# Repacking attention score and row-maximum operands into two 64-partition row groups, with ones rows placed by DMA and the FFN hidden halves in their own buffer

A Trainium2 kernel in raw Bass, reviewed for correctness before it was run.

## The reference

~~~python
import numpy as np
import jax
import jax.numpy as jnp
def _softmax(x, axis=-1):
    return jax.nn.softmax(x, axis=axis)
def _gelu(x):
    return jax.nn.gelu(x, approximate=True)
def _silu(x):
    return jax.nn.silu(x)
def _sigmoid(x):
    return jax.nn.sigmoid(x)
def _layernorm(x, axis=-1, eps=1e-05):
    m = jnp.mean(x, axis=axis, keepdims=True)
    v = jnp.var(x, axis=axis, keepdims=True)
    return (x - m) / jnp.sqrt(v + eps)
def _scatter_add(tgt, idx, src, axis=0):
    return tgt.at[idx].add(src)
def _segment_sum(src, seg, n):
    return jax.ops.segment_sum(src, seg, n)
kernel_name = 'mk_flamingo_gated_d1_seqx_r8_948102'
def setup_inputs(seed: int=0):
    np.random.seed(seed)
    _w = jnp.asarray
    def _rec_inputs():
        import jax
        import jax.numpy as jnp
        _rk = jax.random.key(seed)
        x = -0.0002928 + 1 * jax.random.normal(jax.random.fold_in(_rk, 1), (16, 256, 128), jnp.float32)
        _lenS = 256 - jax.random.randint(jax.random.fold_in(_rk, 7), (16,), 0, max(1, 256 // 4) + 1, jnp.int32)
        _lenS2 = 1601 - jax.random.randint(jax.random.fold_in(_rk, 8), (16,), 0, max(1, 1601 // 4) + 1, jnp.int32)
        _ctx_1024P = jax.random.normal(jax.random.fold_in(_rk, 11), (16, 16, 128), jnp.float32)
        _ctx_1024c = jax.random.dirichlet(jax.random.fold_in(_rk, 511), 0.3 * jnp.ones((16,), jnp.float32), (16, 1601))
        _ctx_1024t = jnp.einsum('bsk,bkd->bsd', _ctx_1024c, _ctx_1024P)
        _ctx_1024t = _ctx_1024t * jax.lax.rsqrt(jnp.mean(jnp.square(_ctx_1024t)) + 1e-12) * 0.953939
        ctx_1024 = -1.39393e-06 + 0.999914 * (_ctx_1024t + 0.3 * jax.random.normal(jax.random.fold_in(_rk, 611), (16, 1601, 128), jnp.float32))
        _g = jax.random.normal(jax.random.fold_in(_rk, 9001), (2, 1), jnp.float32)
        _g = jnp.sign(_g) * jnp.maximum(jnp.abs(_g), 1.0) + (_g == 0) * 1.0
        g_xattn = _g[0]
        g_ffn = _g[1]
        return (x, ctx_1024, g_xattn, g_ffn)
    x, ctx_1024, g_xattn, g_ffn = _rec_inputs()
    def _L0_xattn_setup():
        import jax, jax.numpy as jnp
        import numpy as np
        SCALE = 0.125
        key = jax.random.key(seed)
        ks = jax.random.split(key, 7)
        B, N, Dq, Dkv, H = (2, 256, 128, 128, 16)
        Dh = Dq // H
        return {'q': jax.random.normal(ks[0], (B, N, Dq), dtype=jnp.float32), 'k': jax.random.normal(ks[1], (B, N, Dkv), dtype=jnp.float32), 'v': jax.random.normal(ks[2], (B, N, Dkv), dtype=jnp.float32), 'Wq': jax.random.normal(ks[3], (H, Dq, Dh), dtype=jnp.float32) * 0.02, 'Wk': jax.random.normal(ks[4], (H, Dkv, Dh), dtype=jnp.float32) * 0.02, 'Wv': jax.random.normal(ks[5], (H, Dkv, Dh), dtype=jnp.float32) * 0.02, 'Wo': jax.random.normal(ks[6], (Dq, Dq), dtype=jnp.float32) * 0.02}
    _L0_xattn_all = _L0_xattn_setup()
    _L0_xattn_in = {k: v for k, v in _L0_xattn_all.items() if k in ('Wq', 'Wk', 'Wv', 'Wo')}
    del _L0_xattn_all
    def _L0_ffn_setup():
        import jax, jax.numpy as jnp
        import numpy as np
        N_EMBD = 128
        NUM_EXPERTS = 8
        TOP_K = 2
        def new_gelu(x):
            c = jnp.sqrt(2.0 / jnp.pi).astype(x.dtype)
            return 0.5 * x * (1.0 + jnp.tanh(c * (x + 0.044715 * x ** 3)))
        key = jax.random.key(seed)
        ks = jax.random.split(key, 6)
        C, E, H = (N_EMBD, NUM_EXPERTS, 4 * N_EMBD)
        x = jax.random.normal(ks[0], (4, 256, C), dtype=jnp.float32)
        router_w = 0.02 * jax.random.normal(ks[1], (E, C), dtype=jnp.float32)
        w1 = 0.02 * jax.random.normal(ks[2], (E, H, C), dtype=jnp.float32)
        b1 = jnp.zeros((E, H), dtype=jnp.float32)
        w2 = 0.02 * jax.random.normal(ks[3], (E, C, H), dtype=jnp.float32)
        b2 = jnp.zeros((E, C), dtype=jnp.float32)
        return {'x': x, 'router_w': router_w, 'w1': w1, 'b1': b1, 'w2': w2, 'b2': b2}
    _L0_ffn_all = _L0_ffn_setup()
    _L0_ffn_in = {k: v for k, v in _L0_ffn_all.items() if k in ('router_w', 'w1', 'b1', 'w2', 'b2')}
    del _L0_ffn_all
    return {'x': x, 'ctx_1024': ctx_1024, 'g_xattn': g_xattn, 'g_ffn': g_ffn, 'L0_xattn_Wq': _L0_xattn_in['Wq'], 'L0_xattn_Wk': _L0_xattn_in['Wk'], 'L0_xattn_Wv': _L0_xattn_in['Wv'], 'L0_xattn_Wo': _L0_xattn_in['Wo'], 'L0_ffn_router_w': _L0_ffn_in['router_w'], 'L0_ffn_w1': _L0_ffn_in['w1'], 'L0_ffn_b1': _L0_ffn_in['b1'], 'L0_ffn_w2': _L0_ffn_in['w2'], 'L0_ffn_b2': _L0_ffn_in['b2']}
def reference(x, ctx_1024, g_xattn, g_ffn, L0_xattn_Wq, L0_xattn_Wk, L0_xattn_Wv, L0_xattn_Wo, L0_ffn_router_w, L0_ffn_w1, L0_ffn_b1, L0_ffn_w2, L0_ffn_b2):
    import jax
    import jax.numpy as jnp
    def _L0_xattn_ref(q, k, v, Wq, Wk, Wv, Wo):
        import jax, jax.numpy as jnp
        import numpy as np
        SCALE = 0.125
        qh = jnp.einsum('bnd,hde->bhne', q, Wq)
        kh = jnp.einsum('bmd,hde->bhme', k, Wk)
        vh = jnp.einsum('bmd,hde->bhme', v, Wv)
        scores = jnp.einsum('bhne,bhme->bhnm', qh, kh) * SCALE
        att = jax.nn.softmax(scores, axis=-1)
        out_h = jnp.einsum('bhnm,bhme->bhne', att, vh)
        B, H, N, Dh = out_h.shape
        concat = out_h.transpose(0, 2, 1, 3).reshape(B, N, H * Dh)
        return jnp.einsum('bnd,od->bno', concat, Wo)
    def _L0_ffn_ref(x, router_w, w1, b1, w2, b2):
        import jax, jax.numpy as jnp
        import numpy as np
        N_EMBD = 128
        NUM_EXPERTS = 8
        TOP_K = 2
        def new_gelu(x):
            c = jnp.sqrt(2.0 / jnp.pi).astype(x.dtype)
            return 0.5 * x * (1.0 + jnp.tanh(c * (x + 0.044715 * x ** 3)))
        B, T, C = x.shape
        E = router_w.shape[0]
        x_flat = x.reshape(B * T, C)
        router_logits = x_flat @ router_w.T
        router_probs = jax.nn.softmax(router_logits, axis=-1)
        top_k_probs, top_k_idx = jax.lax.top_k(router_probs, TOP_K)
        top_k_probs = top_k_probs / (top_k_probs.sum(axis=-1, keepdims=True) + 1e-08)
        cw = (jax.nn.one_hot(top_k_idx, E, dtype=x.dtype) * top_k_probs[..., None]).sum(axis=1)
        output = jnp.zeros_like(x_flat)
        for e in range(E):
            h = new_gelu(x_flat @ w1[e].T + b1[e])
            out_e = h @ w2[e].T + b2[e]
            output = output + cw[:, e:e + 1] * out_e
        return output.reshape(B, T, C)
    x = x + jnp.tanh(g_xattn[0]) * _L0_xattn_ref(_layernorm(x, axis=-1), ctx_1024, ctx_1024, L0_xattn_Wq, L0_xattn_Wk, L0_xattn_Wv, L0_xattn_Wo)
    x = x + jnp.tanh(g_ffn[0]) * _L0_ffn_ref(_layernorm(x, axis=-1), L0_ffn_router_w, L0_ffn_w1, L0_ffn_b1, L0_ffn_w2, L0_ffn_b2)
    return x
_drawn_inputs = setup_inputs
def setup_inputs(seed=0):
    import zlib
    import numpy as np
    out = dict(_drawn_inputs(seed))
    spreads = {'L0_ffn_b1': (0.0, 0.491), 'L0_ffn_b2': (0.0, 0.1)}
    factors = {'ctx_1024': 2.91, 'L0_xattn_Wq': 8.0, 'L0_xattn_Wk': 8.0}
    for name, (base, spread) in spreads.items():
        noise = np.random.default_rng([zlib.crc32(name.encode()), seed]).standard_normal(out[name].shape)
        drawn = base * np.exp(spread * noise) if base else spread * noise
        out[name] = jnp.asarray(drawn.astype(out[name].dtype))
    for name, factor in factors.items():
        out[name] = (out[name] * factor).astype(out[name].dtype)
    return out
~~~

## The kernel before

This version passed the check below.

Parts that the change does not touch are left out, as marked.

~~~python
from contextlib import ExitStack
import concourse.bass as bass
import numpy as np
from concourse import mybir
F32 = mybir.dt.float32
F32R = mybir.dt.float32r
I32 = mybir.dt.int32
ALU = mybir.AluOpType
ACT = mybir.ActivationFunctionType
AX = mybir.AxisListType
B, N, D = 16, 256, 128
M = 1601
H, DH = 16, 8
NE, HID = 8, 512
P = 128
SCALE = 0.125
LN_EPS = 1e-5
TOPK_EPS = 1e-8
NT = N // P
TILES = B * NT
HG = 4
NG = H // HG
GROUPS = B * NG
KT = -(-M // P)
UNITS = NG * KT
WIN = 402
WSTART = [0, 400, 800, M - WIN]
NW = len(WSTART)
NMX = HG * NT * NW
KCH = [(0, 401), (401, 400), (801, 400), (1201, 400)]
NK = len(KCH)
VCH = [(0, 4), (4, 4), (8, 4), (12, 1)]
NV = len(VCH)
VC = DH + 1
VW = VC * (H - 1) + 32
PARTS = 3
MAXROW = PARTS * HG * DH
SCORE_ROWS = MAXROW + 2
LAG = 3
AHEAD = KT + 7
ST_BUFS = 3
MX_BUFS = 3
PT_BUFS = 8
BLK = 512
NBLK = B * N // BLK
BT = BLK // P
HC = HID // P
CHUNKS = NBLK * NE * HC
RING = 4
HP_BUFS = 3
HLAG = 3
CWB = 3
K_PART, Q_PART = (0, 1, 0), (0, 0, 1)
GUESS = float(0x5F3759DF)
NEWTON = 3
N_W, N_W2 = 4, 6
N_INIT = 1 + NE
EARLY = 4
W_AT = {36: 0, 39: 1, 42: 2, 45: 3}
K_AT = {14: 0, 16: 1, 18: 2, 20: 3}
PK_AT = {23: 0, 24: 1, 36: 2, 49: 3}
V_AT = {28: 0, 30: 1, 32: 2, 34: 3}
SLOTS = GROUPS * NMX // B
def key_rows(kt):
    return min(P, M - kt * P)
def windows(v):
    out = []
    for G, kt in (divmod(v, KT), divmod(v + 1, KT)):
        if G < GROUPS:
            out += [(G, m) for m in range(kt * NMX // KT, (kt + 1) * NMX // KT)]
    return out
def fifth(ws, n):
    return [w for i, w in enumerate(ws) if i * 5 // len(ws) == n]
def norm_order():
# ... lines 75 to 82 left out
def build(nc, x, ctxT, gates, wq, wk, wv, woT, rwT, w1T, b1T, w2T, b2T, ident, ehots, out):
    norm_no = norm_order()
    norms = sorted(norm_no, key=norm_no.get)
    ctx = ExitStack()
    with ctx:
        def sb(name, shape, dt=F32):
            return ctx.enter_context(nc.sbuf_tensor(name, shape, dt))
        def sem(name):
            return ctx.enter_context(nc.semaphore(name))
        def carve(flat, sizes):
            at, parts = 0, []
            for n in sizes:
                parts.append(flat[:, at:at + n])
                at += n
            return parts
        x_sb = sb("x_sb", [P, TILES, D])
        xn2T = sb("xn2T", [P, B * N])
        kpack = sb("kpack", [P, 2, NG, M], F32R)
        khl = sb("khl", [P, 2, M], F32R)
        qmask = sb("qmask", [P, 2, NG, HG, N], F32R)
        qhl = sb("qhl", [P, 2, N], F32R)
        arena = sb("arena", [P, 2 * M + 2 * KT * VW + PT_BUFS * BLK])
        ctx_f, vaug_f, pt_f = carve(arena, [2 * M, 2 * KT * VW, PT_BUFS * BLK])
        ctx_sb = ctx_f.rearrange("p (k m) -> p k m", k=2)
        vaug = vaug_f.rearrange("p (k t w) -> p k t w", k=2, t=KT)
        pt = pt_f.rearrange("p (k n) -> p k n", k=PT_BUFS)
        hf, cwb, yt, acc = carve(arena, [RING * BLK, CWB * BLK, 2 * BLK, 2 * BLK])
        hf, cwb, yt, acc = (v.rearrange("p (k n) -> p k n", n=BLK) for v in (hf, cwb, yt, acc))
        halves = kpack[:, :, :, :].rearrange("p a g m -> p a (g m)")
        def weights(n, ex):
            at = (ex % EARLY * 3 + n) * HID
            return halves[:, ex // EARLY, at:at + HID]
        w2l, hh, hl = carve(qmask[:, :, :, :, :].rearrange("p a g j n -> p (a g j n)"),
                            [NE * HID, RING * BLK, RING * BLK])
        hh, hl = (v.rearrange("p (k n) -> p k n", n=BLK) for v in (hh, hl))
        xh, xl, cwT = carve(khl[:, :, :].rearrange("p s m -> p (s m)"), [2 * BLK] * 3)
        xh, xl, cwT = (v.rearrange("p (k n) -> p k n", n=BLK) for v in (xh, xl, cwT))
        wq_sb, wk_sb, wv_sb, wo_sb = (sb(n, [P, D]) for n in ("wq_sb", "wk_sb", "wv_sb", "wo_sb"))
        id_sb = sb("id_sb", [P, P])
        rw_sb = sb("rw_sb", [P, NE])
        wraw = sb("wraw", [P, 2, 2, HID])
        b1_sb = sb("b1_sb", [P, NE * HC])
        b2_sb = sb("b2_sb", [P, NE])
        gate = sb("gate", [P, 2])
        tgate = sb("tgate", [P, 2])
        xn = sb("xn", [P, NT, D])
        xnT = sb("xnT", [P, N])
        pv_sb = sb("pv_sb", [P, 2, BLK])
        conc = sb("conc", [P, NT, NG, HG, DH])
        concT = sb("concT", [P, N])
        rden = sb("rden", [P, NT * H // 2])
        mx = sb("mx", [P, NT * HG, NW])
        nmx = sb("nmx", [P, NT * HG])
        mxhl = sb("mxhl", [P, NT, 2, HG], F32R)
        mxT = sb("mxT", [2 * HG, N], F32R)
        bst = sb("bst", [P, NT, 6])
        stat = sb("stat", [P, NT, 2])
# ... lines 140 to 142 left out
        tmp = sb("tmp", [P, NT])
        lg = sb("lg", [P, TILES, NE])
        cw = sb("cw", [P, NT, NE])
        cwhl = sb("cwhl", [P, TILES, 2, NE], F32R)
        eq = sb("eq", [P, NT, NE])
        oh1 = sb("oh1", [P, NT, NE])
        top = sb("top", [P, 4, NT])
        rank = sb("rank", [P, NE])
        ehot_f = sb("ehot_f", [2 * NE, NE])
        ehot = sb("ehot", [2 * NE, NE, P], F32R)
        bank = [ctx.enter_context(nc.psum_tensor(f"bank{i}", [P, BLK], F32)) for i in range(8)]
        st, mxp, pv, misc = bank[0:ST_BUFS], bank[3:3 + MX_BUFS], bank[6], bank[7]
        hp, spread, turn, yp = bank[0:HP_BUFS], bank[3], bank[4], bank[5:7]
        s_w, s_w2, s_x0, s_x = sem("s_w"), sem("s_w2"), sem("s_x0"), sem("s_x")
        s_ctx = [sem("s_ctx0"), sem("s_ctx1")]
        s_wraw = [sem("s_wraw0"), sem("s_wraw1")]
        s_fill, s_init, s_tanh = sem("s_fill"), sem("s_init"), sem("s_tanh")
        s_pool, s_dve = sem("s_pool"), sem("s_dve")
        s_seed, s_xn, s_xp, s_xnT, s_lp, s_x2T = (
            sem(n) for n in ("s_seed", "s_xn", "s_xp", "s_xnT", "s_lp", "s_x2T"))
        s_qp, s_qhi, s_qlo, s_kp, s_khi, s_klo, s_vp, s_v = (
            sem(n) for n in ("s_qp", "s_qhi", "s_qlo", "s_kp", "s_khi", "s_klo", "s_vp", "s_v"))
        s_qd = [[sem(f"s_qd{i}{g}") for g in range(NG)] for i in range(2)]
        s_kd = [[sem(f"s_kd{i}{g}") for g in range(NG)] for i in range(2)]
        s_mxp, s_red, s_mxhl, s_mtp, s_mxT = (
            sem(n) for n in ("s_mxp", "s_red", "s_mxhl", "s_mtp", "s_mxT"))
        s_mxd = [sem("s_mxd0"), sem("s_mxd1")]
        s_st, s_exp, s_pv, s_pvs = sem("s_st"), sem("s_exp"), sem("s_pv"), sem("s_pvs")
        s_f1p, s_conc, s_f2p, s_concT, s_f3p, s_res = (
            sem(n) for n in ("s_f1p", "s_conc", "s_f2p", "s_concT", "s_f3p", "s_res"))
        s_rp, s_lgt, s_lg, s_pe, s_cw = (sem(n) for n in ("s_rp", "s_lgt", "s_lg", "s_pe", "s_cw"))
        s_wh, s_wl, s_xh, s_xl, s_hp, s_hg, s_hh, s_hl, s_f2 = (
            sem(n) for n in ("s_wh", "s_wl", "s_xh", "s_xl", "s_hp", "s_hg", "s_hh", "s_hl", "s_f2"))
        s_cwp, s_cwT, s_cbp, s_cb, s_yt, s_acc, s_tp, s_o, s_out = (
            sem(n) for n in ("s_cwp", "s_cwT", "s_cbp", "s_cb", "s_yt", "s_acc", "s_tp", "s_o",
                             "s_out"))
        block = ctx.enter_context(nc.Block())
        @block.sync
        def _(eng):
# ... lines 182 to 184 left out
            eng.dma_start(ctx_sb[:, 0, :], ctxT[0]).then_inc(s_ctx[0], 16)
            eng.dma_start(id_sb[:, :], ident).then_inc(s_w, 16)
            eng.dma_start(wq_sb[:, :], wq).then_inc(s_w, 16)
            eng.dma_start(wv_sb[:, :], wv).then_inc(s_w, 16)
            eng.dma_start(x_sb[:, NT:TILES, :], xs[:, NT:TILES, :]).then_inc(s_x, 16)
            eng.dma_start(wo_sb[:, :], woT).then_inc(s_w2, 16)
            eng.dma_start(rw_sb[:, :], rwT).then_inc(s_w2, 16)
            eng.dma_start(b1_sb[:, :], b1T).then_inc(s_w2, 16)
            eng.dma_start(b2_sb[:, :], b2T).then_inc(s_w2, 16)
            eng.dma_start(gate[:, :], gates.partition_broadcast(P)).then_inc(s_w2, 16)
            eng.dma_start(ehot_f[:, :], ehots).then_inc(s_w2, 16)
            eng.dma_start(ctx_sb[:, 1, :], ctxT[1]).then_inc(s_ctx[1], 16)
            def pack(b, g):
                if g == 0:
                    eng.wait_ge(s_klo, NK * (b + 1))
                    if b > 1:
                        eng.wait_ge(s_st, 2 * UNITS * (b - 1))
                for part in range(PARTS):
                    r = part * HG * DH
                    eng.dma_start(kpack[r:r + HG * DH, b % 2, g, :].bitcast(F32),
                                  khl[g * HG * DH:(g + 1) * HG * DH, K_PART[part], :]
                                  .bitcast(F32)).then_inc(s_kd[b % 2][g], 16)
                if g == 0:
                    if b < 2:
                        eng.wait_ge(s_fill, b + 1)
                    eng.wait_ge(s_qlo, b + 1)
                for part in range(PARTS):
                    for j in range(HG):
                        h, r = g * HG + j, (part * HG + j) * DH
                        eng.dma_start(qmask[r:r + DH, b % 2, g, j, :].bitcast(F32),
                                      qhl[h * DH:(h + 1) * DH, Q_PART[part], :]
                                      .bitcast(F32)).then_inc(s_qd[b % 2][g], 16)
            def place_maxima(G):
                b, g = divmod(G, NG)
                eng.wait_ge(s_mxT, G + 1)
                for i in range(2):
                    eng.dma_start(qmask[MAXROW + i:MAXROW + i + 1, b % 2, g, :, :].bitcast(F32),
                                  mxT[i * HG:(i + 1) * HG, :].bitcast(F32)
                                  ).then_inc(s_mxd[G % 2], 16)
            def load_expert(ex):
                eng.dma_start(wraw[:, ex % 2, 0, :], w1T[:, ex * HID:(ex + 1) * HID]
                              ).then_inc(s_wraw[ex % 2], 16)
                eng.dma_start(wraw[:, ex % 2, 1, :], w2T[:, ex * HID:(ex + 1) * HID]
                              ).then_inc(s_wraw[ex % 2], 16)
            def load_context(b):
                if b + 2 < B:
                    eng.wait_ge(s_v, NV * (b + 1))
                    eng.dma_start(ctx_sb[:, b % 2, :], ctxT[b + 2]).then_inc(s_ctx[b % 2], 16)
            pack(0, 0)
            pack(0, 1)
            load_context(0)
            load_expert(0)
            load_expert(1)
            place_maxima(0)
            pack(0, 2)
            pack(0, 3)
            for u in range(B * UNITS):
                b, r = divmod(u, UNITS)
                G = u // KT
                if u % KT == 9 and G + 1 < GROUPS:
                    place_maxima(G + 1)
                if b + 1 < B and r in PK_AT:
                    pack(b + 1, PK_AT[r])
                if b + 1 < B and r == 34:
                    load_context(b + 1)
                if b == B - 1 and r in W_AT:
# ... lines 251 to 265 left out
        def _(eng):
# ... lines 267 to 279 left out
                    eng.wait_ge(s_pool, steps + 4)
                    steps += 4
            def norm(kind, b):
                i = norm_no[kind, b]
                eng.wait_ge(s_seed, i + 1)
                finish_root()
                if i > 0:
                    k, before = norms[i - 1]
                    eng.wait_ge(s_xp if k == "X" else s_lp, before + 1)
                for t in range(NT):
                    eng.tensor_scalar(xn[:, t, :], x_sb[:, b * NT + t, :], stat[:, t, 0:1],
                                      rstd[:, t:t + 1], ALU.subtract, ALU.mult).then_inc(s_xn, 1)
            eng.memset(qmask[:, 0, :, :, :].bitcast(F32), 0.0).then_inc(s_fill, 1)
            eng.wait_ge(s_fill, 1)
            norm("X", 0)
            eng.memset(qmask[:, 1, :, :, :].bitcast(F32), 0.0).then_inc(s_fill, 1)
            eng.wait_ge(s_fill, 2)
            eng.memset(kpack[MAXROW:P, :, :, :].bitcast(F32), 1.0).then_inc(s_fill, 1)
            eng.wait_ge(s_fill, 3)
            for b in range(B):
                if b + 1 < B:
                    norm("X", b + 1)
                if b > 0:
                    norm("L", b - 1)
            for g in range(NG):
                eng.wait_ge(s_kd[(B - 1) % 2][g], 16 * PARTS * ((B - 1) // 2 + 1))
            eng.wait_ge(s_x2T, BT // NT)
            eng.tensor_copy(xh[:, 0, :], xn2T[:, 0:BLK]).then_inc(s_xh, 1)
            eng.wait_ge(s_st, 2 * UNITS * (B - 1))
            for ex in range(EARLY):
                eng.wait_ge(s_wraw[ex % 2], 32 * (ex // 2 + 1))
                eng.tensor_copy(weights(0, ex), wraw[:, ex % 2, 0, :])
                eng.tensor_copy(weights(2, ex), wraw[:, ex % 2, 1, :]).then_inc(s_wh, 1)
            norm("L", B - 1)
            added = 0
            for i in range(NBLK * NE):
                k, ex = divmod(i, NE)
                eng.wait_ge(s_yt, i + 1)
                if ex > 0:
                    if added:
                        eng.wait_ge(s_acc, added)
                    eng.tensor_tensor(acc[:, k % 2, :], acc[:, k % 2, :], yt[:, i % 2, :],
                                      ALU.add).then_inc(s_acc, 1)
                    added += 1
        @block.tensor
        def _(eng):
            windows_done = 0
            misc_free = None
            def scores(u, p):
                b, r = divmod(u, UNITS)
                g, kt = divmod(r, KT)
                G, c, n = b * NG + g, 2 * u + p, key_rows(kt)
                if c == 0:
                    eng.wait_ge(s_fill, 3)
                if kt == 0 and p == 0:
                    eng.wait_ge(s_mxd[G % 2], 32 * (G // 2 + 1))
                if c >= ST_BUFS:
                    eng.wait_ge(s_exp, c - ST_BUFS + 1)
                eng.matmul(st[c % ST_BUFS][0:n, :],
                           kpack[0:SCORE_ROWS, b % 2, g, kt * P:kt * P + n],
                           qmask[0:SCORE_ROWS, b % 2, g, 2 * p:2 * p + 2, :],
                           start=True, stop=True).then_inc(s_st, 1)
            def maximum(G, m):
                nonlocal windows_done
                b, g = divmod(G, NG)
                tj, w = divmod(m, NW)
                t, j = divmod(tj, HG)
                if m == 0:
                    eng.wait_ge(s_qd[b % 2][g], 16 * PARTS * HG * (b // 2 + 1))
                    eng.wait_ge(s_kd[b % 2][g], 16 * PARTS * (b // 2 + 1))
                if windows_done >= MX_BUFS:
                    eng.wait_ge(s_red, windows_done - MX_BUFS + 1)
                eng.matmul(mxp[windows_done % MX_BUFS][:, 0:WIN],
                           qmask[0:MAXROW, b % 2, g, j, t * P:(t + 1) * P],
                           kpack[0:MAXROW, b % 2, g, WSTART[w]:WSTART[w] + WIN],
                           start=True, stop=True).then_inc(s_mxp, 1)
                windows_done += 1
            def weighted(u):
                b, r = divmod(u, UNITS)
                g, kt = divmod(r, KT)
                n = key_rows(kt)
                if r == 0:
                    eng.wait_ge(s_v, NV * (b + 1))
                if kt == 0 and u > 0:
                    eng.wait_ge(s_pvs, b * NG + g)
                for j in range(HG):
                    if j % 2 == 0:
                        eng.wait_ge(s_exp, 2 * u + j // 2 + 1)
                    h = g * HG + j
                    ins = eng.matmul(
                        pv[32 * j:32 * j + 32, (g % 2) * N:(g % 2 + 1) * N],
                        vaug[0:n, b % 2, kt, VC * h:VC * h + 32],
                        pt[0:n, (2 * u + j // 2) % PT_BUFS, (j % 2) * N:(j % 2 + 1) * N],
                        start=(kt == 0), stop=(kt == KT - 1), tile_position=(0, 32 * j))
                ins.then_inc(s_pv, 1)
            def turn_maxima(G):
# ... lines 376 to 379 left out
                for t in range(NT):
                    ins = eng.transpose(
                        misc[0:2 * HG, t * P:(t + 1) * P],
                        mxhl[:, t, :, :].rearrange("p s j -> p (s j)").bitcast(F32), id_sb[:, :])
                ins.then_inc(s_mtp, 1)
# ... lines 385 to 424 left out
            def turn_heads(b, i):
                nonlocal misc_free
                eng.wait_ge(*misc_free)
                eng.wait_ge(s_pvs, b * NG + 2 * i + 2)
                for q in range(2 * NT):
                    at = q % NT * 2 + q // NT
                    ins = eng.transpose(misc[:, at * P:(at + 1) * P],
                                        pv_sb[:, i, q * P:(q + 1) * P], id_sb[:, :])
                ins.then_inc(s_f1p, 1)
# ... lines 434 to 477 left out
            for u in range(B * UNITS):
                b, r = divmod(u, UNITS)
                G = u // KT
                if u % 2 == 0:
# ... lines 482 to 523 left out
            eng.wait_ge(s_exp, 2 * B * UNITS)
            eng.wait_ge(s_red, windows_done)
            eng.wait_ge(s_pvs, GROUPS)
            def weight_rows(k):
# ... lines 528 to 538 left out
            def spread_weights(i):
                k, ex = divmod(i, NE)
                if ex == 0:
                    eng.wait_ge(s_cwT, k + 1)
# ... lines 543 to 553 left out
            for q in range(CHUNKS + HLAG + 2 * HC):
                i, c = divmod(q, HC)
                if q < CHUNKS:
                    k, ex = divmod(i, NE)
                    w = slice(c * P, (c + 1) * P)
                    w1h, w1l = weights(0, ex)[:, w], weights(1, ex)[:, w]
# ... lines 560 to 572 left out
                if 0 <= f < CHUNKS:
                    i2, c2 = divmod(f, HC)
                    ex2 = i2 % NE
                    w2h_c = weights(2, ex2)[:, c2 * P:(c2 + 1) * P]
                    w2l_c = w2l[:, (ex2 * HC + c2) * P:(ex2 * HC + c2 + 1) * P]
                    eng.wait_ge(s_hl, f + 1)
                    if c2 == 0 and i2 > 1:
                        eng.wait_ge(s_yt, i2 - 1)
                    y = yp[i2 % 2][:, :]
                    eng.matmul(y, w2h_c, hh[:, f % RING, :], start=(c2 == 0), stop=False)
                    eng.matmul(y, w2h_c, hl[:, f % RING, :], start=False, stop=False)
                    eng.matmul(y, w2l_c, hh[:, f % RING, :], start=False, stop=(c2 == HC - 1)
                               ).then_inc(s_f2, 1)
                i3, c3 = divmod(q - 2 * HC + 1, HC)
                if c3 == 0 and 0 <= i3 < NBLK * NE:
                    if i3 == 0:
                        weight_rows(0)
                    spread_weights(i3)
                if c3 == 2 and i3 >= 0:
                    k3, e3 = divmod(i3, NE)
                    if e3 == 5 and k3 + 1 < NBLK:
                        weight_rows(k3 + 1)
# ... lines 595 to 608 left out
        def _(eng):
# ... lines 610 to 616 left out
            def copy_weighted(G):
                b, g = divmod(G, NG)
                eng.wait_ge(s_pv, KT * (G + 1))
                if b > 0:
                    eng.wait_ge(s_f1p, 2 * (b - 1) + g // 2 + 1)
                cols = slice(g % 2 * N, (g % 2 + 1) * N)
                eng.activation(pv_sb[:, g // 2, cols], pv[:, cols], ACT.Copy).then_inc(s_pvs, 1)
            def copy_rows(b):
                eng.wait_ge(s_xp, b + 1)
                eng.activation(xnT[:, :], misc[:, 0:N], ACT.Copy).then_inc(s_xnT, 1)
            def high_queries(b):
                eng.wait_ge(s_qp, b + 1)
                if b > 0:
                    for g in range(NG):
                        eng.wait_ge(s_qd[(b - 1) % 2][g], 16 * PARTS * HG * ((b - 1) // 2 + 1))
                eng.activation(qhl[:, 0, :], misc[:, 0:N], ACT.Copy).then_inc(s_qhi, 1)
            def high_keys(b, c):
                k0, kn = KCH[c]
                eng.wait_ge(s_kp, NK * b + c + 1)
                if b > 0 and c == 0:
                    for g in range(NG):
                        eng.wait_ge(s_kd[(b - 1) % 2][g], 16 * PARTS * ((b - 1) // 2 + 1))
                src = misc if b > 0 else bank[c]
                eng.activation(khl[:, 0, k0:k0 + kn], src[:, 0:kn], ACT.Copy).then_inc(s_khi, 1)
            def copy_values(b, c):
                t0, tn = VCH[c]
                n = key_rows(t0 + tn - 1)
                eng.wait_ge(s_vp, NV * b + c + 1)
                if b > 1 and c == 0:
                    eng.wait_ge(s_pv, UNITS * (b - 1))
                if b == 0 and c == 0:
                    eng.wait_ge(s_init, N_INIT)
                eng.activation(
                    vaug[0:n, b % 2, t0:t0 + tn, 0:VC * H]
                    .rearrange("p t (h c) -> p t h c", c=VC)[:, :, :, 0:DH],
                    misc[0:n, 0:tn * D].rearrange("p (t h e) -> p t h e", t=tn, e=DH),
                    ACT.Copy).then_inc(s_v, 1)
            def copy_maxima(G):
                eng.wait_ge(s_mtp, G + 1)
                if G > 0:
                    eng.wait_ge(s_mxd[(G - 1) % 2], 32 * ((G - 1) // 2 + 1))
                eng.activation(mxT[:, :], misc[0:2 * HG, 0:N], ACT.Copy).then_inc(s_mxT, 1)
            def copy_concat(b):
                eng.wait_ge(s_f2p, b + 1)
                eng.activation(concT[:, :], misc[:, 0:N], ACT.Copy).then_inc(s_concT, 1)
            def copy_tokens(b):
                eng.wait_ge(s_lp, b + 1)
                eng.activation(xn2T[:, b * N:(b + 1) * N], misc[:, 0:N], ACT.Copy
                               ).then_inc(s_x2T, 1)
            def exp_logits(b):
                l_b = lg[:, b * NT:(b + 1) * NT, :]
                eng.wait_ge(s_lg, b + 1)
                eng.activation(l_b, l_b, ACT.Exp).then_inc(s_pe, 1)
            for c in range(NK):
                high_keys(0, c)
            copy_rows(0)
            high_queries(0)
            for c in range(NV):
                copy_values(0, c)
            copy_maxima(0)
            for u in range(B * UNITS):
                b, r = divmod(u, UNITS)
                G = u // KT
                ended = u >= LAG and (u - LAG) % KT == KT - 1
# ... lines 681 to 709 left out
            for q in range(CHUNKS + 2 * HC):
                i, c = divmod(q, HC)
                k, ex = divmod(i, NE)
                if q < CHUNKS:
                    eng.wait_ge(s_hp, q + 1)
                    if q >= RING:
                        eng.wait_ge(s_hl, q - RING + 1)
                    eng.activation(hf[:, q % RING, :], hp[q % HP_BUFS][:, :], ACT.Gelu_apprx_tanh,
                                   bias=b1_sb[:, ex * HC + c:ex * HC + c + 1]).then_inc(s_hg, 1)
                    if q % 2 == 0:
                        eng.wait_ge(s_hg, q + 1)
                        if q >= RING:
                            eng.wait_ge(s_f2, q - RING + 1)
                        eng.activation(hh[:, q % RING, :], hf[:, q % RING, :], ACT.Copy
                                       ).then_inc(s_hh, 1)
                    if c == 0 and k == 0 and EARLY <= ex + 1 < NE:
# ... lines 726 to 729 left out
                    if c == 1 and ex == NE - 1 and k + 1 < NBLK:
                        if k > 0:
                            eng.wait_ge(s_hp, HC * NE * k)
                        eng.activation(xh[:, (k + 1) % 2, :], xn2T[:, (k + 1) * BLK:(k + 2) * BLK],
                                       ACT.Copy).then_inc(s_xh, 1)
                i3, c3 = divmod(q - 2 * HC + 1, HC)
                if c3 == 0 and 0 <= i3 < NBLK * NE:
                    if i3 == 0:
# ... lines 738 to 744 left out
                if c3 == 2 and i3 >= 0:
                    k3, e3 = divmod(i3, NE)
                    if e3 == 5 and k3 + 1 < NBLK:
                        eng.wait_ge(s_cwp, k3 + 2)
# ... lines 749 to 759 left out
        def _(eng):
            windows_done = 0
            own = 0
            ranks = rank[:, :].unsqueeze(1).to_broadcast([P, NT, NE])
            p1, p2, den, key = (top[:, n, :] for n in range(4))
            one, two = oh1[:, :, :], cw[:, :, :]
            def per_tile(ap):
                return ap.unsqueeze(2).to_broadcast([P, NT, NE])
            def norm_step(kind, b, n):
                nonlocal own
# ... lines 770 to 863 left out
                if n == 0:
                    eng.tensor_copy(mxhl[:, :, 0, :], neg).then_inc(s_dve, 1)
                    own += 1
                else:
                    eng.tensor_tensor(mxhl[:, :, 1, :], neg, mxhl[:, :, 0, :].bitcast(F32),
                                      ALU.subtract).then_inc(s_mxhl, 1)
            def small(b, w):
                if w < 5 and b + 1 < B:
                    norm_step("X", b + 1, w)
                elif 34 <= w < 39 and b > 0:
                    norm_step("L", b - 1, w - 34)
                elif 68 <= w < 70 and b > 0:
                    logit_step(b - 1, w - 68)
                elif 80 <= w < 104 and b > 0:
                    routing_step(b - 1, w - 80)
            def maximum(G, m):
                nonlocal windows_done, own
                tj, w = divmod(m, NW)
                eng.wait_ge(s_mxp, windows_done + 1)
                if m == 0 and G > 0:
                    eng.wait_ge(s_dve, own)
                eng.tensor_reduce(mx[:, tj, w:w + 1], mxp[windows_done % MX_BUFS][:, 0:WIN],
                                  AX.X, ALU.max).then_inc(s_red, 1)
                windows_done += 1
                if G > 0 and m < 2:
                    split_step(m)
                if m == NMX - 1:
                    eng.wait_ge(s_red, windows_done)
                    if G > 0:
                        eng.wait_ge(s_mtp, G)
                    eng.tensor_reduce(nmx[:, :], mx[:, :, :], AX.X, ALU.max,
                                      negate=True).then_inc(s_dve, 1)
                    own += 1
                    if G == GROUPS - 1:
                        split_step(0)
                        split_step(1)
            def low_queries(b):
                eng.wait_ge(s_qhi, b + 1)
                eng.tensor_tensor(qhl[:, 1, :], misc[:, 0:N], qhl[:, 0, :].bitcast(F32),
                                  ALU.subtract).then_inc(s_qlo, 1)
            def low_keys(b, c):
                k0, kn = KCH[c]
                eng.wait_ge(s_khi, NK * b + c + 1)
                src = misc if b > 0 else bank[c]
                eng.tensor_tensor(khl[:, 1, k0:k0 + kn], src[:, 0:kn],
                                  khl[:, 0, k0:k0 + kn].bitcast(F32),
                                  ALU.subtract).then_inc(s_klo, 1)
            def divide(b, i):
                nonlocal own
                eng.wait_ge(s_f1p, 2 * b + i + 1)
                fin = misc[:, :].rearrange("p (q c) -> p q c", c=32)
                eng.reciprocal(rden[:, :], fin[:, :, DH]).then_inc(s_dve, 1)
                own += 1
                eng.wait_ge(s_dve, own)
                if i == 0 and b > 0:
                    eng.wait_ge(s_f2p, b)
                eng.tensor_tensor(
                    conc[:, :, 2 * i:2 * i + 2, :, :].rearrange("p t g j e -> p t (g j) e"),
                    fin[:, :, 0:DH].rearrange("p (t h) e -> p t h e", t=NT),
                    rden[:, :].rearrange("p (t h) -> p t h", t=NT).unsqueeze(3)
                    .to_broadcast([P, NT, H // 2, DH]),
                    ALU.mult).then_inc(s_conc, 1)
            def add_attention(b):
# ... lines 927 to 931 left out
                                         ALU.mult, ALU.add).then_inc(s_res, 1)
            def copy_logits(b):
                eng.wait_ge(s_rp, b + 1)
                eng.tensor_copy(lg[:, b * NT:(b + 1) * NT, :].rearrange("p t e -> p (t e)"),
                                misc[:, 0:NT * NE]).then_inc(s_lgt, 1)
            def low_tokens(k):
                eng.wait_ge(s_xh, k + 1)
                eng.tensor_tensor(xl[:, k % 2, :], xn2T[:, k * BLK:(k + 1) * BLK],
                                  xh[:, k % 2, :].bitcast(F32), ALU.subtract).then_inc(s_xl, 1)
            def low_weights(ex):
                eng.wait_ge(s_wh, ex + 1)
                eng.tensor_tensor(weights(1, ex), wraw[:, ex % 2, 0, :],
                                  weights(0, ex).bitcast(F32), ALU.subtract)
                eng.tensor_tensor(w2l[:, ex * HID:(ex + 1) * HID], wraw[:, ex % 2, 1, :],
                                  weights(2, ex).bitcast(F32), ALU.subtract).then_inc(s_wl, 1)
            for n in range(5):
                norm_step("X", 0, n)
            eng.memset(vaug, 1.0).then_inc(s_init, 1)
            for ex in range(NE):
                eng.memset(rank[:, ex:ex + 1], float(NE - ex)).then_inc(s_init, 1)
            for c in range(NK):
                low_keys(0, c)
            low_queries(0)
            for v in range(0, AHEAD, 2):
                for w in windows(v):
                    maximum(*w)
                if v == KT + 1:
                    eng.wait_ge(s_init, N_INIT)
            for u in range(B * UNITS):
                b, r = divmod(u, UNITS)
                if r == 0:
                    slot = 0
                if u % 2 == 0:
                    ws = windows(u + AHEAD)
                for n in ((0, 1) if u % 2 == 0 else (2, 3, 4)):
# ... lines 967 to 987 left out
                if b == B - 1:
                    if r == 35:
                        low_tokens(0)
                        eng.wait_ge(s_w2, 16 * N_W2)
                        eng.tensor_copy(ehot[:, :, :], ehot_f[:, :].unsqueeze(2)
                                        .to_broadcast([2 * NE, NE, P])).then_inc(s_dve, 1)
                        own += 1
                    elif r in W_AT:
# ... lines 996 to 1003 left out
            for q in range(CHUNKS + 3 * HC):
                i, c = divmod(q, HC)
                k, ex = divmod(i, NE)
                if q < CHUNKS:
                    eng.wait_ge(s_hg, q + 1)
                    if q >= RING:
                        eng.wait_ge(s_f2, q - RING + 1)
                    if q % 2 == 0:
                        eng.wait_ge(s_hh, q // 2 + 1)
                    else:
                        eng.tensor_copy(hh[:, q % RING, :], hf[:, q % RING, :]).then_inc(s_dve, 1)
                        own += 1
                        eng.wait_ge(s_dve, own)
                    eng.tensor_tensor(hl[:, q % RING, :], hf[:, q % RING, :],
                                      hh[:, q % RING, :].bitcast(F32),
                                      ALU.subtract).then_inc(s_hl, 1)
                    if c == 0 and k == 0 and EARLY <= ex + 1 < NE:
                        low_weights(ex + 1)
                    if c == 1 and ex == NE - 1 and k + 1 < NBLK:
                        low_tokens(k + 1)
                i3, c3 = divmod(q - 2 * HC, HC)
                if c3 == 0 and 0 <= i3 < NBLK * NE:
                    k3, e3 = divmod(i3, NE)
                    eng.wait_ge(s_f2, HC * (i3 + 1))
                    eng.wait_ge(s_cb, i3 + 1)
# ... lines 1029 to 1054 left out
_INS = ["x", "ctxT", "gates", "wq", "wk", "wv", "woT", "rwT", "w1T", "b1T", "w2T", "b2T", "ident",
        "ehots"]
def _lay_out(i):
    a = {k: np.asarray(v) for k, v in i.items()}
    heads = lambda w: w.transpose(1, 0, 2).reshape(D, D)
    return {
# ... lines 1061 to 1067 left out
        "rwT": a["L0_ffn_router_w"].T,
        "w1T": a["L0_ffn_w1"].transpose(2, 0, 1).reshape(D, NE * HID),
        "b1T": a["L0_ffn_b1"].reshape(NE * HC, P).T,
        "w2T": a["L0_ffn_w2"].transpose(0, 2, 1).reshape(NE * HC, P, D).transpose(1, 0, 2)
        .reshape(P, NE * HID),
        "b2T": a["L0_ffn_b2"].T,
        "ident": np.eye(P, dtype=np.float32),
        "ehots": np.tile(np.eye(NE, dtype=np.float32), (2, 1)),
    }
def kernel(**inputs):
# ... lines 1078 to 1082 left out
    for name in _INS:
        a = np.ascontiguousarray(laid[name])
        arrays[f"in_{name}"] = a
        args.append(nc.dram_tensor(f"in_{name}", a.shape, mybir.dt.from_np(a.dtype),
                                   kind="ExternalInput").ap())
    out = nc.dram_tensor("out_x", (B * N, D), F32, kind="ExternalOutput").ap()
# ... lines 1089 to 1092 left out
~~~

## The change

The change splits the four heads of a group into two row groups of two heads, at partitions 0 and 64, so that score and row-maximum matmuls contract 50 and 48 rows instead of 98 and 96 and neighbouring matmuls use different halves of the array. `qmask` then needs two head columns per group instead of four, which halves it. The freed space goes to `hparts`, which holds the FFN hidden splits. The constant rows of `kpack` start at partitions 48 and 112, so they are filled by DMA from a small `ones` tile instead of a memset.

~~~diff
--- before.py
+++ after.py
@@ -33,10 +33,14 @@
 NV = len(VCH)
 VC = DH + 1
 VW = VC * (H - 1) + 32
 PARTS = 3
-MAXROW = PARTS * HG * DH
+RG = 2
+JJ = HG // RG
+PART_ROWS = JJ * DH
+MAXROW = PARTS * PART_ROWS
 SCORE_ROWS = MAXROW + 2
+RSTEP = P // RG
 LAG = 3
 AHEAD = KT + 7
 ST_BUFS = 3
 MX_BUFS = 3
@@ -53,9 +57,9 @@
 K_PART, Q_PART = (0, 1, 0), (0, 0, 1)
 GUESS = float(0x5F3759DF)
 NEWTON = 3
 N_W, N_W2 = 4, 6
-N_INIT = 1 + NE
+N_INIT = 2 + NE
 EARLY = 4
 W_AT = {36: 0, 39: 1, 42: 2, 45: 3}
 K_AT = {14: 0, 16: 1, 18: 2, 20: 3}
 PK_AT = {23: 0, 24: 1, 36: 2, 49: 3}
@@ -98,9 +102,11 @@
         x_sb = sb("x_sb", [P, TILES, D])
         xn2T = sb("xn2T", [P, B * N])
         kpack = sb("kpack", [P, 2, NG, M], F32R)
         khl = sb("khl", [P, 2, M], F32R)
-        qmask = sb("qmask", [P, 2, NG, HG, N], F32R)
+        qmask = sb("qmask", [P, 2, NG, JJ, N], F32R)
+        hparts = sb("hparts", [P, 2 * RING * BLK], F32R)
+        ones = sb("ones", [2, M])
         qhl = sb("qhl", [P, 2, N], F32R)
         arena = sb("arena", [P, 2 * M + 2 * KT * VW + PT_BUFS * BLK])
         ctx_f, vaug_f, pt_f = carve(arena, [2 * M, 2 * KT * VW, PT_BUFS * BLK])
         ctx_sb = ctx_f.rearrange("p (k m) -> p k m", k=2)
@@ -111,10 +117,10 @@
         halves = kpack[:, :, :, :].rearrange("p a g m -> p a (g m)")
         def weights(n, ex):
             at = (ex % EARLY * 3 + n) * HID
             return halves[:, ex // EARLY, at:at + HID]
-        w2l, hh, hl = carve(qmask[:, :, :, :, :].rearrange("p a g j n -> p (a g j n)"),
-                            [NE * HID, RING * BLK, RING * BLK])
+        w2l = qmask[:, :, :, :, :].rearrange("p a g j n -> p (a g j n)")
+        hh, hl = carve(hparts, [RING * BLK, RING * BLK])
         hh, hl = (v.rearrange("p (k n) -> p k n", n=BLK) for v in (hh, hl))
         xh, xl, cwT = carve(khl[:, :, :].rearrange("p s m -> p (s m)"), [2 * BLK] * 3)
         xh, xl, cwT = (v.rearrange("p (k n) -> p k n", n=BLK) for v in (xh, xl, cwT))
         wq_sb, wk_sb, wv_sb, wo_sb = (sb(n, [P, D]) for n in ("wq_sb", "wk_sb", "wv_sb", "wo_sb"))
@@ -156,8 +162,9 @@
         s_w, s_w2, s_x0, s_x = sem("s_w"), sem("s_w2"), sem("s_x0"), sem("s_x")
         s_ctx = [sem("s_ctx0"), sem("s_ctx1")]
         s_wraw = [sem("s_wraw0"), sem("s_wraw1")]
         s_fill, s_init, s_tanh = sem("s_fill"), sem("s_init"), sem("s_tanh")
+        s_ones = sem("s_ones")
         s_pool, s_dve = sem("s_pool"), sem("s_dve")
         s_seed, s_xn, s_xp, s_xnT, s_lp, s_x2T = (
             sem(n) for n in ("s_seed", "s_xn", "s_xp", "s_xnT", "s_lp", "s_x2T"))
         s_qp, s_qhi, s_qlo, s_kp, s_khi, s_klo, s_vp, s_v = (
@@ -198,30 +205,36 @@
                 if g == 0:
                     eng.wait_ge(s_klo, NK * (b + 1))
                     if b > 1:
                         eng.wait_ge(s_st, 2 * UNITS * (b - 1))
-                for part in range(PARTS):
-                    r = part * HG * DH
-                    eng.dma_start(kpack[r:r + HG * DH, b % 2, g, :].bitcast(F32),
-                                  khl[g * HG * DH:(g + 1) * HG * DH, K_PART[part], :]
-                                  .bitcast(F32)).then_inc(s_kd[b % 2][g], 16)
+                for rg in range(RG):
+                    h0 = (g * RG + rg) * PART_ROWS
+                    for part in range(PARTS):
+                        r = rg * RSTEP + part * PART_ROWS
+                        eng.dma_start(kpack[r:r + PART_ROWS, b % 2, g, :].bitcast(F32),
+                                      khl[h0:h0 + PART_ROWS, K_PART[part], :]
+                                      .bitcast(F32)).then_inc(s_kd[b % 2][g], 16)
                 if g == 0:
                     if b < 2:
                         eng.wait_ge(s_fill, b + 1)
                     eng.wait_ge(s_qlo, b + 1)
-                for part in range(PARTS):
-                    for j in range(HG):
-                        h, r = g * HG + j, (part * HG + j) * DH
-                        eng.dma_start(qmask[r:r + DH, b % 2, g, j, :].bitcast(F32),
+                for j in range(HG):
+                    rg, jj = divmod(j, JJ)
+                    h = g * HG + j
+                    for part in range(PARTS):
+                        r = rg * RSTEP + part * PART_ROWS + jj * DH
+                        eng.dma_start(qmask[r:r + DH, b % 2, g, jj, :].bitcast(F32),
                                       qhl[h * DH:(h + 1) * DH, Q_PART[part], :]
                                       .bitcast(F32)).then_inc(s_qd[b % 2][g], 16)
             def place_maxima(G):
                 b, g = divmod(G, NG)
                 eng.wait_ge(s_mxT, G + 1)
                 for i in range(2):
-                    eng.dma_start(qmask[MAXROW + i:MAXROW + i + 1, b % 2, g, :, :].bitcast(F32),
-                                  mxT[i * HG:(i + 1) * HG, :].bitcast(F32)
-                                  ).then_inc(s_mxd[G % 2], 16)
+                    for rg in range(RG):
+                        r = rg * RSTEP + MAXROW + i
+                        eng.dma_start(qmask[r:r + 1, b % 2, g, :, :].bitcast(F32),
+                                      mxT[i * HG + rg * JJ:i * HG + (rg + 1) * JJ, :].bitcast(F32)
+                                      ).then_inc(s_mxd[G % 2], 16)
             def load_expert(ex):
                 eng.dma_start(wraw[:, ex % 2, 0, :], w1T[:, ex * HID:(ex + 1) * HID]
                               ).then_inc(s_wraw[ex % 2], 16)
                 eng.dma_start(wraw[:, ex % 2, 1, :], w2T[:, ex * HID:(ex + 1) * HID]
@@ -229,8 +242,15 @@
             def load_context(b):
                 if b + 2 < B:
                     eng.wait_ge(s_v, NV * (b + 1))
                     eng.dma_start(ctx_sb[:, b % 2, :], ctxT[b + 2]).then_inc(s_ctx[b % 2], 16)
+            eng.wait_ge(s_init, 1)
+            for i in range(2):
+                for rg in range(RG):
+                    r = rg * RSTEP + MAXROW
+                    eng.dma_start(kpack[r:r + 2, i, :, :].bitcast(F32),
+                                  ones[:, :].unsqueeze(1).to_broadcast([2, NG, M])
+                                  ).then_inc(s_ones, 16)
             pack(0, 0)
             pack(0, 1)
             load_context(0)
             load_expert(0)
@@ -293,17 +313,15 @@
             eng.wait_ge(s_fill, 1)
             norm("X", 0)
             eng.memset(qmask[:, 1, :, :, :].bitcast(F32), 0.0).then_inc(s_fill, 1)
             eng.wait_ge(s_fill, 2)
-            eng.memset(kpack[MAXROW:P, :, :, :].bitcast(F32), 1.0).then_inc(s_fill, 1)
-            eng.wait_ge(s_fill, 3)
             for b in range(B):
                 if b + 1 < B:
                     norm("X", b + 1)
                 if b > 0:
                     norm("L", b - 1)
             for g in range(NG):
-                eng.wait_ge(s_kd[(B - 1) % 2][g], 16 * PARTS * ((B - 1) // 2 + 1))
+                eng.wait_ge(s_kd[(B - 1) % 2][g], 16 * RG * PARTS * ((B - 1) // 2 + 1))
             eng.wait_ge(s_x2T, BT // NT)
             eng.tensor_copy(xh[:, 0, :], xn2T[:, 0:BLK]).then_inc(s_xh, 1)
             eng.wait_ge(s_st, 2 * UNITS * (B - 1))
             for ex in range(EARLY):
@@ -329,30 +347,32 @@
                 b, r = divmod(u, UNITS)
                 g, kt = divmod(r, KT)
                 G, c, n = b * NG + g, 2 * u + p, key_rows(kt)
                 if c == 0:
-                    eng.wait_ge(s_fill, 3)
+                    eng.wait_ge(s_ones, 16 * 2 * RG)
                 if kt == 0 and p == 0:
-                    eng.wait_ge(s_mxd[G % 2], 32 * (G // 2 + 1))
+                    eng.wait_ge(s_mxd[G % 2], 32 * RG * (G // 2 + 1))
                 if c >= ST_BUFS:
                     eng.wait_ge(s_exp, c - ST_BUFS + 1)
                 eng.matmul(st[c % ST_BUFS][0:n, :],
-                           kpack[0:SCORE_ROWS, b % 2, g, kt * P:kt * P + n],
-                           qmask[0:SCORE_ROWS, b % 2, g, 2 * p:2 * p + 2, :],
+                           kpack[p * RSTEP:p * RSTEP + SCORE_ROWS, b % 2, g, kt * P:kt * P + n],
+                           qmask[p * RSTEP:p * RSTEP + SCORE_ROWS, b % 2, g, :, :],
                            start=True, stop=True).then_inc(s_st, 1)
             def maximum(G, m):
                 nonlocal windows_done
                 b, g = divmod(G, NG)
-                tj, w = divmod(m, NW)
-                t, j = divmod(tj, HG)
+                tjw, rg = divmod(m, RG)
+                tj, w = divmod(tjw, NW)
+                t, jj = divmod(tj, JJ)
+                r = rg * RSTEP
                 if m == 0:
                     eng.wait_ge(s_qd[b % 2][g], 16 * PARTS * HG * (b // 2 + 1))
-                    eng.wait_ge(s_kd[b % 2][g], 16 * PARTS * (b // 2 + 1))
+                    eng.wait_ge(s_kd[b % 2][g], 16 * RG * PARTS * (b // 2 + 1))
                 if windows_done >= MX_BUFS:
                     eng.wait_ge(s_red, windows_done - MX_BUFS + 1)
                 eng.matmul(mxp[windows_done % MX_BUFS][:, 0:WIN],
-                           qmask[0:MAXROW, b % 2, g, j, t * P:(t + 1) * P],
-                           kpack[0:MAXROW, b % 2, g, WSTART[w]:WSTART[w] + WIN],
+                           qmask[r:r + MAXROW, b % 2, g, jj, t * P:(t + 1) * P],
+                           kpack[r:r + MAXROW, b % 2, g, WSTART[w]:WSTART[w] + WIN],
                            start=True, stop=True).then_inc(s_mxp, 1)
                 windows_done += 1
             def weighted(u):
                 b, r = divmod(u, UNITS)
@@ -634,9 +654,9 @@
                 k0, kn = KCH[c]
                 eng.wait_ge(s_kp, NK * b + c + 1)
                 if b > 0 and c == 0:
                     for g in range(NG):
-                        eng.wait_ge(s_kd[(b - 1) % 2][g], 16 * PARTS * ((b - 1) // 2 + 1))
+                        eng.wait_ge(s_kd[(b - 1) % 2][g], 16 * RG * PARTS * ((b - 1) // 2 + 1))
                 src = misc if b > 0 else bank[c]
                 eng.activation(khl[:, 0, k0:k0 + kn], src[:, 0:kn], ACT.Copy).then_inc(s_khi, 1)
             def copy_values(b, c):
                 t0, tn = VCH[c]
@@ -653,9 +673,9 @@
                     ACT.Copy).then_inc(s_v, 1)
             def copy_maxima(G):
                 eng.wait_ge(s_mtp, G + 1)
                 if G > 0:
-                    eng.wait_ge(s_mxd[(G - 1) % 2], 32 * ((G - 1) // 2 + 1))
+                    eng.wait_ge(s_mxd[(G - 1) % 2], 32 * RG * ((G - 1) // 2 + 1))
                 eng.activation(mxT[:, :], misc[0:2 * HG, 0:N], ACT.Copy).then_inc(s_mxT, 1)
             def copy_concat(b):
                 eng.wait_ge(s_f2p, b + 1)
                 eng.activation(concT[:, :], misc[:, 0:N], ACT.Copy).then_inc(s_concT, 1)
@@ -877,13 +897,15 @@
                 elif 80 <= w < 104 and b > 0:
                     routing_step(b - 1, w - 80)
             def maximum(G, m):
                 nonlocal windows_done, own
-                tj, w = divmod(m, NW)
+                tjw, rg = divmod(m, RG)
+                tj, w = divmod(tjw, NW)
+                at = tj // JJ * HG + rg * JJ + tj % JJ
                 eng.wait_ge(s_mxp, windows_done + 1)
                 if m == 0 and G > 0:
                     eng.wait_ge(s_dve, own)
-                eng.tensor_reduce(mx[:, tj, w:w + 1], mxp[windows_done % MX_BUFS][:, 0:WIN],
+                eng.tensor_reduce(mx[:, at, w:w + 1], mxp[windows_done % MX_BUFS][:, 0:WIN],
                                   AX.X, ALU.max).then_inc(s_red, 1)
                 windows_done += 1
                 if G > 0 and m < 2:
                     split_step(m)
@@ -945,8 +967,9 @@
                 eng.tensor_tensor(w2l[:, ex * HID:(ex + 1) * HID], wraw[:, ex % 2, 1, :],
                                   weights(2, ex).bitcast(F32), ALU.subtract).then_inc(s_wl, 1)
             for n in range(5):
                 norm_step("X", 0, n)
+            eng.memset(ones[:, :], 1.0).then_inc(s_init, 1)
             eng.memset(vaug, 1.0).then_inc(s_init, 1)
             for ex in range(NE):
                 eng.memset(rank[:, ex:ex + 1], float(NE - ex)).then_inc(s_init, 1)
             for c in range(NK):
~~~

## The check

The check is the build for the chip, then a run in the instruction-level simulator with its race detector on. The run must end, and the outputs must be finite and agree with the reference within bounds. The ways it can end:

A. it passes
B. a data race: two accesses to the same memory (SBUF, PSUM or DRAM) that nothing orders, a PSUM bank conflict among them
C. a semaphore race: a wait that different increments can meet, or an increment or clear that is not ordered with a wait and can change what the wait sees
D. deadlock or hang: instructions wait on each other for ever, whether the build finds the cycle, the simulator stops, or the run times out
E. NaN or inf turns up in an output or on the way
F. wrong values: finite, but they differ from the reference by more than the check allows
G. a read of memory that was never written or still holds another tile's data, or an access out of bounds
H. the build refuses the kernel: no space, an operand or instruction that the hardware rules do not allow, or a check of the builder such as low-precision accumulation
I. the chip stops the program with an error

## The review, before the run

**Layout.** `PART_ROWS` is 16, `MAXROW` 48, `SCORE_ROWS` 50 and `RSTEP` 64. A key row is `rg*64 + part*16 + jj*8`, loaded from khl row `(g*2+rg)*16 + jj*8`. That equals `(g*4+rg*2+jj)*8 = h*8`. The query block for head h lands on the same row, in column block jj. Score half p therefore covers heads 2p and 2p+1, the old `2*p:2*p+2`, so the exp and weighted stages see the same order.

**Maxima.** PE and DVE decode m identically: `rg = m%2`, then w, then (t, jj). DVE writes `at = t*4 + rg*2 + jj`, which is the old (t, j) order. The 32 values of m cover 8×4 entries once. `mxT` row `i*4 + rg*2 + jj` goes to `qmask` row `rg*64+48+i`, block jj, which is correct.

**Counts.**
- `s_kd`: 6 DMAs give 96 per (b, g). All three visible waits use `16 * RG * PARTS`.
- `s_qd`: still 12 DMAs, 192, unchanged.
- `s_mxd`: 4 DMAs give 64 per group. Both visible waits use `32 * RG`.
- `s_ones`: 4 DMAs give 64, matching `16 * 2 * RG`.
- `s_init`: 1 + 1 + 8 = 10 = `N_INIT`. The sync wait for 1 is met by the `ones` memset, the first of DVE's in-order increments.
- `s_fill`: now ends at 2. The wait for 3 was replaced, and `pack` needs at most 2.

**Startup.** Sync blocks on `s_init` only after issuing the input loads. DVE reaches the memset after `norm_step("X", 0, n)`, which depends on no pack DMA. No cycle appears.

**Uninitialised rows.** Rows 50–63 and 114–127 of `kpack` are no longer filled. Matmuls read only 0–49 and 64–113 until `weights` overwrites all partitions. `qmask` is still zeroed, and PE is ordered after that through `s_fill`, the sync queue and `s_qd`.

**Reuse of qmask as `w2l`.** It holds 2·4·2·256 = 4096 elements, exactly `NE*HID`, so `w2l` now spans both batch slots.
- Experts 0–3 occupy slot 0. They are written during batch 15 after `s_wh`, which the Pool engine raises after `s_st >= 2*UNITS*(B-1)`. Batch 14 has finished with the slot by then.
- Experts 4–7 occupy slot 1, still live in batch 15. They are written only in the FFN loop after `s_hg`. Its chain is gelu, `s_hp`, then PE past `wait_ge(s_exp, 2*B*UNITS)`. All score reads precede it.
- `hh` and `hl` now alias nothing.

**PSUM and array rules.** The Trainium skill's PSUM page reports a collision when different row tiles write one bank × quadrant at once. Adjacent tiles use different banks in the rotations of 3. Reuse of a bank waits for `s_exp` or `s_red`. Both operands start at 0 or 64, contract at most 64 rows, and write from partition 0. The TensorE page makes the start partitions decide the row tile. No `tile_position` is passed, so the builder must derive 64 for an F32R matmul; that is a residual doubt.

**DMA shapes.** `place_maxima` goes from [2,256] to [1,2,256], the same form as the accepted [4,256] to [1,4,256]. The ones source repeats along a middle dimension, which a source may do. Rows 48 and 112 are reached by DMA rather than by an engine.

**Numerics.** The same three products and two maximum terms are summed. The removed rows contributed zeros.

**Least trusted: SBUF space.** `qmask` loses 16,384 B, `hparts` takes 16,384 B, and `ones` adds 6,404 B on every partition. The visible tensors plus three assumed [P, NT] ones sum to about 212,600 B. Rounding each to 32 B gives about 212,830 B. The SBUF page's usable figure, about 208 KiB, is 212,992 B. It fits by a few hundred bytes at most; coarser alignment or a larger reserve would refuse it.

The second risk is an old count for `s_kd`, `s_mxd` or `s_fill` in an omitted line. Every consumer that needs one is visible and updated.

Chances: A 0.70, B 0.05, C 0.02, D 0.03, E 0.01, F 0.03, G 0.02, H 0.13, I 0.01.

Forecast: A.

## The result

The version passed the check. It also gave the right result on a Trainium2 chip.

## Which parts matter

Each of these was run through the same check:

- the change without its part at lines 211 to 298 (from `for part in range(PARTS):`) of the kernel before: was refused by the build ("IndexError: index 2 for dimension 3 is out of range [0, 2) for [128, 2, 4, 2, 256]. Note bass does not support negative indexing. /   line 1103, in kernel: build(nc, *args, out) /   line 187, in build: @block.sync")
- the change without its part at lines 305 to 340 (from `eng.wait_ge(s_kd[(B - 1) % 2][g], 16 * PARTS * ((B - 1) // 2 + 1))`) of the kernel before: was refused by the build ("IndexError: slice (Some(2), Some(4), None) for dimension 3 is out of range [0, 2] for [128, 2, 4, 2, 256] /   line 1112, in kernel: build(nc, *args, out) /   line 342, in build: @block.tensor")

## Why

**The two engines count the same order.** PE and DVE both decode `tjw, rg = divmod(m, RG)`. DVE stores at `at = tj // JJ * HG + rg * JJ + tj % JJ`, which is t*4 + j, so the 32 windows fill all 8 rows of `mx` by 4 windows once each. `place_maxima` then takes `mxT` rows `i * HG + rg * JJ` to row 48 + i of row group rg. Had DVE kept the old decoding, a row's offset could have come from other heads. That offset cancels against the ones column of `vaug`, so the harm would be overflow or underflow in exp. Not run.

**Counts grew with the DMAs.**
- One `pack` now adds 6 × 16 = 96 to `s_kd`, and the three waits shown use `16 * RG * PARTS`.
- `place_maxima` adds 4 × 16 = 64 to `s_mxd`, and both waits use `32 * RG`.
- `s_qd` stays at 12 × 16 = 192.

An old 48 on `s_kd` would have let `maximum` read key rows with some of the DMAs outstanding. An old 32 on `s_mxd` would have let scores read maxima rows still being written. Not run.

**The constant rows.** With `MAXROW` at 48, the slice of the old `memset(kpack[MAXROW:P, ...])` would start at partition 48 and take in rows 64–111, where `pack` now puts keys. The new DMAs write only rows 48–49 and 112–113, which no `pack` touches. PE waits for all four with `eng.wait_ge(s_ones, 16 * 2 * RG)`. The window matmuls read 48 rows and need no such wait. A `wait_ge(s_fill, 3)` left on PE would hang, because `s_fill` now ends at 2. Not run.

**Startup.** Sync's `eng.wait_ge(s_init, 1)` is right because the `ones` memset is the first `s_init` increment. With `vaug` filled first, the wait could pass before `ones` was written. DVE reaches that memset without needing any pack, so there is no cycle.

**A longer alias.** `qmask` now holds 4096 elements, exactly `NE * HID`. Before, all of `w2l` fitted in batch slot 0. Now experts 4–7 land in slot 1, which batch 15 still uses.
- Experts 0–3 are written after `s_wh`, which Pool raises after `s_st` reaches `2 * UNITS * (B - 1)`.
- Experts 4–7 wait for `s_hg`, which follows `s_hp`, and PE gets there only after `s_exp` reaches `2 * B * UNITS` and every window is reduced.

Writing expert 4's columns of `w2l` during batch 15's attention could have overwritten live queries. Not run.

**PSUM.** Neighbouring score and window matmuls use different row groups, but `c % ST_BUFS` and `windows_done % MX_BUFS` put them in different banks. Within each rotation a bank comes back only after `s_exp` or `s_red` for its earlier use.

**Space.** The tensors shown come to about 212,600 bytes per partition, counting three small left-out ones by estimate. The build accepted them.

**What the runs settle.** Leaving out the first part fails with `IndexError: index 2 for dimension 3 is out of range [0, 2)`, which fits the old `pack` indexing `j` up to 3. Leaving out the second fails on `slice (Some(2), Some(4), None)`, which fits the old `2 * p:2 * p + 2` at p = 1. They show that these two places must change with the shape of `qmask`. Both stopped in the build, so neither tests a semaphore count, the ones rows or the alias. Those rest on reading and on the pass.

## On a chip

This version also gave the right result on a Trainium2 chip, so its row placement works there at least in the runs made. Those runs do not cover every timing: that row-tiled matmuls never meet in one bank rests on the code's bank rotation and its `s_exp` and `s_red` waits, against the PSUM rule cited in the review. No timing is shown, so any gain from the two row groups is open.

## The review in hindsight

The forecast of A was right. What decided it was recounting each semaphore whose DMA count had changed against its waits, and tracing `w2l` into the second batch slot, where it found the chain from `s_hg` back to `s_exp`. It also checked that adjacent row tiles use different banks, not only that the operands line up.

Its largest doubt, SBUF space, was worked to about 212,600 bytes and left open by a few hundred; the build closed it. The doubt over the array position of the F32R matmuls at partition 64 is closed as well, by the pass and the chip run.

One statement reaches too far: "Every consumer that needs one is visible and updated" cannot be known while lines are left out. The pass, not the reading, answers for those lines. It also did not say that the old memset's row range would now cover packed keys.

## What to carry to other kernels

When a layout is split into row groups, recount every semaphore whose DMA count changed, at every consumer, and check that producer and consumer decode the loop index the same way. When a buffer shrinks, look again at everything that aliases it: a view that fitted in a dead half may now reach a live one. When matmuls move to different row tiles, check that neighbours write different PSUM banks or are ordered by a wait or an explicit drain, and that a bank comes back to another row tile only after its earlier use is ordered in the same way. A build error on an old index shows only that this place must change with the layout; it says nothing about the waits.
